# A change to a kernel

A Trainium2 kernel in raw Bass. Each change is traced through the code before it is run; then its result is given, and at the end why.

## The inputs

From the reference program:

~~~python
kernel_name = 'mk_adaln_d2_jaxref_r4_48ee40'
~~~

The reference program's inputs, by name, type and shape:

~~~text
L0_attn_x: float32 [4, 1024, 256]
L0_attn_w_qkv: float32 [768, 256]
L0_attn_w_conv1: float32 [256]
L0_ffn_Wr: float32 [48, 256]
L0_ffn_W1: float32 [48, 4, 256, 256]
L0_ffn_b1: float32 [48, 4, 256]
L0_ffn_W2: float32 [48, 4, 256, 64]
L0_ffn_b2: float32 [48, 4, 64]
L0_c: float32 [4, 256]
L0_wmod: float32 [256, 1536]
L1_attn_Wq: float32 [256, 16, 64]
L1_attn_Wk: float32 [256, 16, 64]
L1_attn_Wv: float32 [256, 16, 64]
L1_attn_Wo: float32 [16, 64, 256]
L1_attn_proj: float32 [64, 64]
L1_attn_W1: float32 [256, 1024]
L1_attn_b1: float32 [1024]
L1_attn_W2: float32 [1024, 256]
L1_attn_b2: float32 [256]
L1_attn_ln1_g: float32 [256]
L1_attn_ln1_b: float32 [256]
L1_attn_ln2_g: float32 [256]
L1_attn_ln2_b: float32 [256]
L1_ffn_W1: float32 [256, 1024]
L1_ffn_b1: float32 [1024]
L1_ffn_quantum_phases: float32 [1024]
L1_ffn_quantum_weights_real: float32 [1024]
L1_ffn_quantum_weights_imag: float32 [1024]
L1_ffn_W2: float32 [1024, 256]
L1_ffn_b2: float32 [256]
L1_c: float32 [4, 256]
L1_wmod: float32 [256, 1536]
~~~

## The kernel

This version passes the check below. Parts that the changes do not touch are left out, as marked.

~~~python
from contextlib import ExitStack
import concourse.bass as bass
from concourse import mybir
ALU = mybir.AluOpType
ACT = mybir.ActivationFunctionType
AX = mybir.AxisListType
F32 = mybir.dt.float32
F32R = mybir.dt.float32r
I32 = mybir.dt.int32
U32 = mybir.dt.uint32
P = 128
B, N, D = 4, 1024, 256
T = B * N
NT = T // P
TB = N // P
KD = D // P
G = 4
GT = G * P
NG = NT // G
E, S, M = 48, 4, 256
KS = D // S
# ... lines 22 to 26 left out
CF = DFF // P
# ... lines 28 to 32 left out
SA, CA, GA, SB, CB, GB = range(6)
# ... lines 34 to 36 left out
class Steps:
    def __init__(self, eng, sem, base=0):
        self.eng, self.sem, self.base, self.n = eng, sem, base, 0
# ... lines 40 to 44 left out
    def sync(self):
        self.eng.wait_ge(self.sem, self.base + self.n)
# ... lines 47 to 51 left out
class Maker:
    def __init__(self, nc, ctx):
        self.nc, self.ctx, self.signals = nc, ctx, []
    def sb(self, name, shape, dt=F32):
        return self.ctx.enter_context(self.nc.sbuf_tensor(name, shape, dt))
    def ps(self, name, shape, dt=F32):
        return self.ctx.enter_context(self.nc.psum_tensor(name, shape, dt))
    def sem(self, name):
        handle = self.nc.alloc_semaphore(name=name)
        self.signals.append(handle)
        return handle
# ... lines 63 to 66 left out
def layer_norm_stats(v, mv_spare, st, mv, var, tiles, x_tile, eps, var_ready):
# ... lines 68 to 74 left out
    v.eng.tensor_scalar(var[:, 0:tiles], mv[:, 0:tiles, 1], eps, None, ALU.add).then_inc(var_ready, 1)
def rsqrt_rows(pool, rstd, var, minus_half, tiles, rstd_ready):
    pool.tensor_tensor(rstd[:, 0:tiles], var[:, 0:tiles], minus_half[:, 0:tiles], ALU.pow).then_inc(rstd_ready, 1)
SHIFT_A, GAIN_A, SHIFT_B, GAIN_B = range(4)
FIRST_TILES, SECOND_TILES, FRONT_UPDATES = 2 * TB, 3 * TB // 2, 2 * G
def front(nc, mk, g, a):
    with ExitStack() as ctx:
# ... lines 82 to 94 left out
        dot, moved, coef, pair = t.sb("dot", [P, NT]), t.sb("moved", [P, NT]), t.sb("coef", [P, NT]), t.sb("pair", [P, 2, NT])
# ... lines 96 to 111 left out
        c_in, w_in, small_in, wmod_in = mk.sem("c_in"), mk.sem("w_in"), mk.sem("small_in"), [mk.sem("wmod_in0"), mk.sem("wmod_in1")]
# ... lines 113 to 137 left out
        with nc.Block() as block:
            @block.sync
            def _(sp):
# ... lines 141 to 143 left out
                weight = [a[f"L{l}_wmod"].rearrange("(k p) n -> p k n", p=P) for l in range(2)]
                sp.dma_start(wmod[:, 0, :, 0:2 * D], weight[0][:, :, 0:2 * D]).then_inc(wmod_in[0], 16)
                for b in range(B):
                    sp.dma_start(g.x[:, b * TB:(b + 1) * TB, :], source[b]).then_inc(x_in[b], 16)
                sp.dma_start(wmod[:, 0, :, 2 * D:], weight[0][:, :, 2 * D:]).then_inc(wmod_rest, 16)
                sp.dma_start(wmod[:, 1], weight[1]).then_inc(wmod_in[1], 16)
# ... lines 150 to 152 left out
                for s in (GA, GB):
                    sp.dma_start(mod[:, :, s, :], g.mod_dram[0].rearrange("b (s d) -> b s d", s=6)[:, s, :].partition_broadcast(P)).then_inc(gate_in, 16)
# ... lines 155 to 163 left out
            def _(act):
                act.dma_start(wqkv[:], a["L0_attn_w_qkv"].rearrange("(j p) c -> p j c", p=P)).then_inc(w_in, 16)
                act.dma_start(wconv[:], a["L0_attn_w_conv1"].rearrange("(j p) -> p j", p=P), allow_slow_non_contiguous=True).then_inc(w_in, 16)
# ... lines 167 to 169 left out
                act.activation(c_exp[:].rearrange("p l k b -> p (l k b)"), C_T, ACT.Exp, scale=-1.0).then_inc(c_exped, 1)
                act.wait_ge(w_turned, 1)
                for i in range(2):
                    act.activation(wT[:, i], wide[:, 2 * i:2 * i + 2, :], ACT.Copy).then_inc(w_copied, 1)
                for u in range(KD * FIRST_TILES // G):
                    n, k = u // KD, u % KD
                    act.wait_ge(x_turned, u + 1)
                    act.activation(xT[:, k, n * GT:(n + 1) * GT], ring[:, u % 2, :], ACT.Copy).then_inc(xT_ready, 1)
                def rows_of(l):
                    act.wait_ge(rows_done, l + 1)
                    act.activation(rows[:, l].rearrange("b s d -> b (s d)"), ring[0:B].rearrange("b i n -> b (i n)"), ACT.Copy).then_inc(rows_copied, 1)
                rows_of(0)
                act.wait_ge(mix_done, 1)
                act.activation(mix[:], mix_ps[0:B, 0:D], ACT.Copy).then_inc(mix_copied, 1)
# ... lines 184 to 189 left out
                act.activation(pair[:, 1, :], dot[:], ACT.Exp).then_inc(score_exp, 1)
                act.wait_ge(mix2_done, 1)
                act.activation(mix[:], mix_ps[0:B, 0:D], ACT.Copy).then_inc(mix_copied, 1)
                act.wait_ge(small_in, 32)
            @block.gpsimd
            def _(pool):
                pool.memset(g.ident[:], 0.0).then_inc(zeroed, 1)
# ... lines 197 to 373 left out
            def _(pe):
# ... lines 375 to 432 left out
                pe.wait_ge(w_in, 32)
# ... lines 434 to 462 left out
                sum_of(ALL, [pair[:].rearrange("p i n -> p (i n)")]).then_inc(all_done, 1)
# ... lines 464 to 474 left out
                for k in range(KD):
                    last = pe.transpose(ATTN[:, k * B:(k + 1) * B], keys[:, k * P:(k + 1) * P], g.ident[0:B, 0:B])
# ... lines 477 to 489 left out
                pe.transpose(PEAK_T, peak[:], g.ident[:]).then_inc(peak_turned, 1)
# ... lines 491 to 496 left out
                sum_of(ALL2, [pair[:].rearrange("p i n -> p (i n)")]).then_inc(all2_done, 1)
# ... lines 498 to 508 left out
RING = 8
TOP = 8
PHASES = 3
EP = E // PHASES
LISTS = P // EP
AHEAD, STARTS, ROUND_SLOTS, COUNTS_AT = 8, (0, 0, 12), (0, 4, 8), (0, 8, 24)
HALF = P // 2
FOLD_SLOT, ELU_SLOT, WAVE_SLOT = 3, 5, 7
def expert_choice(nc, mk, g, a):
    with ExitStack() as ctx:
# ... lines 519 to 525 stand in the diff
        lists = t.sb("lists", [P, PHASES, GT])
        h_dram = nc.dram_tensor("h_dram", (T, D), F32, kind="Internal").ap()
        sums = g.expert_sums
        w_in = [mk.sem(f"w_in{q}") for q in range(RING)]
        mod = g.modb[:].rearrange("p b (s d) -> p b s d", s=6)
# ... lines 531 to 537 stand in the diff
        w_raw = [flat(FOLD_SLOT + i).rearrange("p (k n) -> p k n", k=KD) for i in range(2)]
        w_elu = [flat(ELU_SLOT).rearrange("p (k n) -> p k n", k=KD), flat(ELU_SLOT + 1).rearrange("p (c n) -> p c n", c=CF)]
        w_wave = flat(WAVE_SLOT).rearrange("p (k n) -> p k n", k=KD)
        proj_in, fold_in, elu_w_in, wave_w_in = mk.sem("proj_in"), [mk.sem("fold_in0"), mk.sem("fold_in1")], mk.sem("elu_w_in"), mk.sem("wave_w_in")
        with ExitStack() as c3:
            t = Maker(nc, c3)
            stage = t.sb("logits_rows", [E, 2, GT])
            z, hg = t.sb("z", [P, 2, G, D]), t.sb("hg", [P, 2, G, D])
            hT = t.sb("hT", [P, 2, KD, GT])
            wrT = t.sb("wrT", [P, KD, E])
            st, mv, var, rstd, shift = (t.sb("st1", [P, G, 6]), t.sb("mv1", [P, 2, G, 2]), t.sb("var1", [P, 2, G]), t.sb("rstd1", [P, 2, G]),
                                        t.sb("shift1", [P, 2, G]))
            tp, lp, back = t.ps("tp1", [P, 2, KD, GT]), t.ps("lp1", [P, 2, GT]), t.ps("back1", [P, G, D])
# ... lines 551 to 556 left out
            with nc.Block() as block:
# ... lines 558 to 582 left out
                def _(dve):
# ... lines 584 to 596 left out
                    def logits_copy(n):
# ... lines 598 to 600 left out
                        dve.tensor_copy(stage[:, n % 2, :], lp[0:E, n % 2, :]).then_inc(logits_out, 1)
# ... lines 602 to 613 left out
                def _(act):
# ... lines 615 to 622 left out
                    def modulate(n):
# ... lines 624 to 626 left out
                        for k in range(KD):
                            last = act.activation(hT[:, n % 2, k, :], tp[:, n % 2, k, :], ACT.Identity,
                                                  scale=g.modT[:, GAIN_B, k, n // 2:n // 2 + 1], bias=g.modT[:, SHIFT_B, k, n // 2:n // 2 + 1])
                        last.then_inc(hT_ready, 1)
                    def load_ahead(n):
# ... lines 632 to 637 left out
                        if n == 4:
                            act.dma_start(w_wave, a["L1_ffn_W1"].rearrange("(k p) n -> p k n", p=P)).then_inc(wave_w_in, 16)
                    def rows(n):
# ... lines 641 to 643 left out
                        act.activation(hg[:, n % 2], back[:], ACT.Copy).then_inc(h_ready, 1)
                    act.wait_ge(wrT_done, 1)
                    act.activation(wrT[:], lp[:, 0, 0:KD * E].rearrange("p (k e) -> p k e", k=KD), ACT.Copy).then_inc(wrT_copied, 1)
                    act.activation(b1T[:].rearrange("p (i r) k -> p k i r", i=2),
                                   tp[:, 1, 0, 0:2 * 2 * 2 * E].rearrange("p (k i r) -> p k i r", k=KD, i=2),
                                   ACT.Copy).then_inc(wrT_copied, 1)
# ... lines 650 to 657 left out
                def _(pe):
                    for k in range(KD):
                        pe.transpose(lp[:, 0, k * E:(k + 1) * E], g.wr[:, k * P:(k + 1) * P], g.ident[0:E, 0:E])
                        for i in range(2):
                            last = pe.transpose(tp[:, 1, 0, (2 * k + i) * 2 * E:(2 * k + i + 1) * 2 * E],
                                                g.b1_rows[:, i, k::KD], g.ident[0:2 * E, 0:2 * E])
                    last.then_inc(wrT_done, 1)
                    pe.wait_ge(wrT_copied, 2)
                    def half_logits(n, c):
                        last = pe.matmul(lp[0:E, n % 2, :], wrT[:, c, :], hT[:, n % 2, c, :], start=(c == 0), stop=(c == KD - 1))
                        if c == KD - 1:
                            last.then_inc(logits_done, 1)
                    for n in range(NG):
# ... lines 671 to 673 left out
                        for c in range(KD):
                            for j in range(G):
                                last = pe.transpose(tp[:, n % 2, c, j * P:(j + 1) * P], z[:, n % 2, j, c * P:(c + 1) * P], g.ident[:])
# ... lines 677 to 682 left out
                        for j in range(G):
                            for c in range(KD):
                                last = pe.transpose(back[:, j, c * P:(c + 1) * P], hT[:, n % 2, c, j * P:(j + 1) * P], g.ident[:])
# ... lines 686 to 690 left out
        with ExitStack() as c2:
            t = Maker(nc, c2)
            XG, LEAD = 8, 5
            slot = t.sb("slot", [P, XG, 1], U32)
# ... lines 695 to 705 stand in the diff
            edge_row, edge, stat, pos = t.sb("edge_row", [EP, 2]), t.sb("edge", [P, 2]), t.sb("stat", [P, 3]), t.sb("pos", [P, 7])
            off, shifts, bits_u, bits = t.sb("off", [P, 1], U32), t.sb("shifts", [P, 7], U32), t.sb("bits_u", [P, 7], U32), t.sb("bits", [P, 2, 7])
            rows_i, sign_i, sign = t.sb("rows_i", [P, 1], I32), t.sb("sign_i", [P, 1], I32), t.sb("list_sign", [P, 1])
# ... lines 709 to 717 left out
            GB_, DB_, N_, REM, OFF, ROOM, TAKEN = range(7)
            xg_in = [mk.sem(f"xg_in{q}") for q in range(XG)]
            slot_set, turned, xT_ready, up_done, gelu_done, down_done, y_ready = (
# ... lines 721 to 727 stand in the diff
            fold_out = [mk.sem("fold_out0"), mk.sem("fold_out1")]
            elu_consts, wave_consts, consts_out = mk.sem("elu_consts"), mk.sem("wave_consts_done"), mk.sem("consts_out")
# ... lines 730 to 736 left out
            with nc.Block() as block:
                @block.sync
# ... lines 739 to 744 stand in the diff
                    mod_columns = g.mod_dram[1].rearrange("b (s k p) -> s k p b", s=6, k=KD)
                    for k in range(KD):
                        sp.dma_start(g.gain_col[:, k, :], mod_columns[CB, k], allow_slow_non_contiguous=True).then_inc(cols_in, 16)
                        sp.dma_start(g.shift_col[:, k, :], mod_columns[SB, k], allow_slow_non_contiguous=True).then_inc(cols_in, 16)
# ... lines 749 to 753 left out
                    sp.dma_start(mod[:, :, 0:GB, :], g.mod_dram[1].rearrange("b (s d) -> b s d", s=6)[:, 0:GB, :].partition_broadcast(P)).then_inc(mod_in, 16)
# ... lines 755 to 759 left out
                    for e in range(E - RING):
                        sp.wait_ge(y_biased, e + 1)
                        load_expert(sp, e + RING, e % RING)
                    sp.wait_ge(mod_in, 16)
                @block.gpsimd
                def _(pool):
                    def carry_wait(n):
                        pool.wait_ge(carried, n)
                        pool.tensor_tensor(g.pool_spare[:], g.minus_half[:, 0:1], g.minus_half[:, 0:1],
                                           ALU.add).then_inc(carried, 1)
                    def gather(e):
# ... lines 771 to 777 left out
                        pool.indirect_dma_start(out=xg[:, e % XG, :], out_offset=None, in_=h_dram,
                                                in_offset=bass.IndirectOffsetOnAxis(ap=slot[:, e % XG], axis=0)).then_inc(xg_in[e % XG], 16)
                    steps = iter(range(1, 3 * E))
                    def carry():
                        carry_wait(next(steps))
                    def scatter(e):
                        pool.wait_ge(y_ready, e + 1 + 2)
                        carry()
                        pool.indirect_dma_start(out=sums[e % 2], out_offset=bass.IndirectOffsetOnAxis(ap=slot[:, e % XG], axis=0),
# ... lines 787 to 803 left out
                    pool.sem_inc(carried, 1)
                    pool.sem_inc(y_free, 2)
                    for e in range(LEAD):
                        gather(e)
                    for e in range(E):
                        scatter(e)
                        if e + LEAD < E:
                            gather(e + LEAD)
                        if e:
                            pool.wait_ge(added[(e - 1) % 2], 16 * ((e + 1) // 2))
                            pool.sem_inc(y_free, 1)
                    for done in added:
                        pool.wait_ge(done, 16 * (E // 2))
                @block.scalar
                def _(act):
                    def x_copy(e):
                        act.wait_ge(turned, e + 1)
                        act.activation(xT[:, e % 2], x_ps[:, e % 2, :].rearrange("p (k n) -> p k n", k=KD), ACT.Copy).then_inc(xT_ready, 1)
                    def gelu(e):
                        act.wait_ge(up_done, e + 1)
                        for s in range(S):
                            for c in range(KD):
                                last = act.activation(act_h[:, e % 2, s * KD + c, :], h_ps[:, e % 2, s * KD + c, :], ACT.Gelu,
# ... lines 827 to 835 stand in the diff
                    act.wait_ge(fold_turned, 1)
                    act.wait_ge(blank, 1)
                    for i in range(2):
                        rows = slice(i * DH, (i + 1) * DH)
                        last = act.activation(features[rows, i * MF:(i + 1) * MF], fold_ps[rows, 0:MF], ACT.Copy, scale=DN)
                    last.then_inc(fold_copied, 1)
                    for i in range(2):
                        act.wait_ge(fold_turned, i + 2)
                        act.activation(w_turned[:].rearrange("p c d -> p (c d)"), fold_ps, ACT.Copy).then_inc(fold_copied, 1)
                        act.wait_ge(fold_done, i + 1)
                        act.activation(w_raw[i].rearrange("p k n -> p (k n)"), fold_ps, ACT.Copy).then_inc(fold_ready, 1)
                        act.wait_ge(fold_ready, i + 1)
                        act.dma_start(g.folded[i].rearrange("(k p) n -> p k n", p=P), w_raw[i]).then_inc(fold_out[i], 16)
                    act.wait_ge(elu_consts, 1)
# ... lines 850 to 855 stand in the diff
                    x_copy(0)
                    x_copy(1)
                    gelu(0)
                    x_copy(2)
# ... lines 860 to 872 stand in the diff
                    def rounds(p, first, count):
                        for n in range(first, first + count):
                            cols = slice(n * TOP, (n + 1) * TOP)
                            v(dve.max(top[:, cols], lists[:, p, :]))
                            v(dve.max_index(at[:, cols], top[:, cols], lists[:, p, :]))
                            if n < CAP // TOP - 1:
                                v(dve.match_replace(lists[:, p, :], top[:, cols], lists[:, p, :], LOWEST))
                    def listed(p):
                        dve.sem_inc(found, 1)
                        v(dve.tensor_copy(at_f[:], at[:]))
# ... lines 883 to 890 stand in the diff
                            v.mark(dve.tensor_tensor(to[:, :, 0, :], of[:, :, 0, :], of[:, :, 1, :], ALU.max))
                            v.mark(dve.tensor_tensor(to[:, :, 1, :], of[:, :, 0, :], of[:, :, 1, :], ALU.min))
                            v.sync()
                        dve.sem_inc(sorted_lists, 1)
                    def first_level(p):
                        dve.wait_ge(lists_sent, p + 1)
                        v(dve.tensor_tensor(order[:, 0, :], pick_ps[0:HALF, 1, P:2 * P], kept[:], ALU.max))
                        v(dve.tensor_scalar(order[:, 0, :], order[:, 0, :], sign[0:HALF, :], None, ALU.mult))
                        sort(HALF)
                    def next_level(p, i, rows):
                        dve.wait_ge(pairs_sent, 2 * p + i)
                        v(dve.tensor_copy(kept[0:rows, :], pick_ps[0:rows, 0, 0:P]))
                        v(dve.scalar_tensor_tensor(order[0:rows, 0, :], pick_ps[0:rows, 0, P:2 * P], -1.0, kept[0:rows, :], ALU.mult, ALU.max))
# ... lines 904 to 913 left out
                    def counts(p):
                        dve.wait_ge(edge_sent, p + 1)
                        v.mark(dve.tensor_copy(edge[:, 0:1], pick_ps[:, 0, 0:1]))
                        v.mark(dve.tensor_scalar(edge[:, 1:2], pick_ps[:, 0, 1:2], -1.0, None, ALU.mult))
# ... lines 918 to 922 left out
                    def placed(p):
# ... lines 924 to 927 left out
                        v.mark(dve.tensor_copy(pos[:, 0:3], pick_ps[:, 0, 4:7]))
                        v.mark(dve.tensor_scalar(col(REM), pick_ps[:, 0, 8:9], -1.0, float(CAP), ALU.mult, ALU.add))
# ... lines 930 to 937 left out
                        v.mark(dve.tensor_tensor(bits_u[:], off[:].to_broadcast([P, 7]), shifts[:], ALU.logical_shift_right))
# ... lines 939 to 956 left out
                    def indices(p):
                        dve.wait_ge(gathered, p + 1)
                        v(dve.tensor_copy(index[:, p * EP:(p + 1) * EP], pick_ps[:, 1, 0:EP]))
                        dve.sem_inc(indexed, 1)
                    def weights(p):
                        dve.wait_ge(weighed, p + 1)
                        v(dve.reciprocal(inv[:], pick_ps[:, 0, 32:32 + EP]))
                        v(dve.tensor_tensor(weight[:, p * EP:(p + 1) * EP], pick_ps[:, 0, 16:16 + EP], inv[:], ALU.mult))
# ... lines 965 to 971 stand in the diff
                    v(dve.memset(stat[:, 2:3], 1.0))
                    for i in range(2):
                        v(dve.tensor_copy(picks[:, i, :].rearrange("p (q e) -> p q e", e=EP), of_pair(g.ident[:], i)))
# ... lines 975 to 998 left out
                    for e in range(E):
# ... lines 1000 to 1032 left out
                def _(pe):
                    def turn_top(p):
                        pe.wait_ge(found, p + 1)
                        pe.wait_ge(picked, 1)
                        pe.matmul(pick_ps[0:HALF, 0, 0:P], picks[:, 0, :], top[:], start=True, stop=True)
                        pe.transpose(pick_ps[:, 1, 0:P], top[:], g.ident[:]).then_inc(top_turned, 1)
                    def send_lists(p):
                        pe.wait_ge(topT_ready, p + 1)
                        pe.matmul(pick_ps[0:HALF, 1, P:2 * P], topT[:], g.flip[:], start=True, stop=True).then_inc(lists_sent, 1)
                    def send_pairs(p, i, rows):
                        pe.wait_ge(sorted_lists, 2 * p + i)
                        for x in range(2):
                            last = pe.matmul(pick_ps[0:rows // 2, 0, x * P:(x + 1) * P], picks[0:rows, x, 0:rows // 2], order[0:rows, 1, :],
                                             start=True, stop=True)
                        last.then_inc(pairs_sent, 1)
                    def send_edge(p):
                        pe.wait_ge(edged, p + 1)
                        pe.matmul(pick_ps[:, 0, 0:2], same[0:EP, :], edge_row[:], start=True, stop=True).then_inc(edge_sent, 1)
                    def rank(p):
# ... lines 1052 to 1054 left out
                        pe.matmul(pick_ps[:, 0, 4:7], before[:], stat[:], start=True, stop=True)
                        pe.matmul(pick_ps[:, 0, 8:9], same[:], stat[:, 0:1], start=True, stop=True).then_inc(ranked, 1)
                    def join_indices(p):
                        pe.wait_ge(shifted, p + 1)
                        pe.matmul(pick_ps[:, 1, 0:EP], moved[:, 1, :], by_expert[:], start=True, stop=True).then_inc(gathered, 1)
                    def join_weights(p):
                        pe.wait_ge(valued, p + 1)
                        pe.matmul(pick_ps[:, 0, 16:16 + EP], moved_w[:, 1, :], by_expert[:], start=True, stop=True)
                        pe.matmul(pick_ps[:, 0, 32:32 + EP], g.ones[:], by_total[:], start=True, stop=True).then_inc(weighed, 1)
                    def turn(e):
                        pe.wait_ge(xg_in[e % XG], 16 * (e // XG + 1))
                        for k in range(KD):
# ... lines 1067 to 1073 stand in the diff
                                for k in range(KD):
                                    last = pe.matmul(h_ps[:, e % 2, s * KD + c, :], w1[:, e % RING, s, k, c::KD], xT[:, e % 2, k, :],
                                                     start=(k == 0), stop=(k == KD - 1))
                        last.then_inc(up_done, 1)
                    def down(e):
# ... lines 1079 to 1090 stand in the diff
                    folded_w = fold_ps.rearrange("p (k n) -> p k n", k=KD)
                    for i in range(2):
                        pe.wait_ge(fold_in[i], 16)
# ... lines 1094 to 1096 left out
                        for c in range(CH):
                            for k in range(KD):
                                last = pe.transpose(turned_w[:, c, k * P:(k + 1) * P], w_raw[i][:, k, c * P:(c + 1) * P], g.ident[:])
# ... lines 1100 to 1109 left out
                    for c in range(CF):
                        for k in range(KD):
                            pe.matmul(fold_ps[:, c:c + 1], w_elu[0][:, k, c * P:(c + 1) * P], g.ln1_col[:, 1, k:k + 1],
                                      start=(k == 0), stop=(k == KD - 1))
                    pe.wait_ge(w2_summed, CF - 1)
                    pe.matmul(fold_ps[:, 512:512 + D], g.ones[:], w2_part[:], start=True, stop=True).then_inc(elu_consts, 1)
# ... lines 1116 to 1123 stand in the diff
                    send_pairs(0, 1, HALF)
                    send_pairs(0, 2, 2 * EP)
                    send_edge(0)
# ... lines 1127 to 1130 left out
                    pe.wait_ge(consts_out, 1)
                    up(0)
                    turn(1)
                    for e in range(E):
                        if e + 1 < E:
# ... lines 1136 to 1141 stand in the diff
                            if e == COUNTS_AT[p] - 3:
                                send_lists(p)
                            if e == COUNTS_AT[p] - 2:
                                send_pairs(p, 1, HALF)
# ... lines 1146 to 1150 left out
                                rank(p)
                            if e == COUNTS_AT[p] + 3:
                                join_indices(p)
# ... lines 1154 to 1159 stand in the diff
TURN_STEP = G - 2
def split_products(pe, out, x, w, cols, start, stop):
    pe.matmul(out, x[0], w[0][:, cols], start=start, stop=False)
    pe.matmul(out, x[0], w[1][:, cols], start=False, stop=False)
    return pe.matmul(out, x[1], w[0][:, cols], start=False, stop=stop)
def project_tile(pe, out, hT, w, j):
    for half in range(2):
        cols = slice(half * 512, (half + 1) * 512)
        for k in range(KD):
            x = [part[:, k, j * P:(j + 1) * P] for part in hT]
            last = split_products(pe, out[:, cols], x, [part[:, k, :] for part in w], cols, k == 0, k == KD - 1)
# ... lines 1171 to 1182 left out
def performer_keys(nc, mk, g, a, f):
    use, order = key_ring_order()
    with ExitStack() as ctx:
# ... lines 1186 to 1194 left out
        acc, ring = t.ps("k_acc", [P, KD, HD]), t.ps("k_ring", [P, 2, HD])
# ... lines 1196 to 1199 left out
        w_in, w_high, w_low = mk.sem("kw_in"), mk.sem("kw_high"), mk.sem("kw_low")
# ... lines 1201 to 1204 left out
        peak_part, carried, peak_all, neg_ready, exp_done = (mk.sem("k_peak_part"), mk.sem("k_carried"), mk.sem("k_peak_all"),
# ... lines 1206 to 1211 left out
        with nc.Block() as block:
            @block.sync
            def _(sp):
# ... lines 1215 to 1225 left out
                sp.dma_start(raw[0], a["L1_attn_Wk"].rearrange("(k p) h d -> p k (h d)", p=P)).then_inc(w_in, 16)
                sp.dma_start(raw[1], f.folded[0].rearrange("(k p) n -> p k n", p=P)).then_inc(w_in, 16)
# ... lines 1228 to 1243 left out
            def _(pool):
# ... lines 1245 to 1247 left out
                def peak_of(n):
                    pool.wait_ge(peak_part, n + 1)
                    pool.tensor_tensor(g.pool_spare[:], tile_peak[:], tile_peak[:], ALU.add).then_inc(carried, 1)
                    pool.partition_all_reduce(g.pool_max[:], tile_peak[:], P, bass.bass_isa.ReduceOp.max).then_inc(peak_all, 1)
# ... lines 1252 to 1269 left out
            def _(dve):
# ... lines 1271 to 1284 left out
                def rows(n):
# ... lines 1286 to 1292 left out
                    dve.tensor_tensor(h, h, mod[:, b:b + 1, SA, :].to_broadcast([P, G, D]), ALU.add).then_inc(h_ready, 1)
# ... lines 1294 to 1304 left out
                def shift(i):
                    n, j = i // G, i % G
                    ps = slot(use["dash", i])
# ... lines 1308 to 1310 left out
                    dve.tensor_tensor(dash[:, n % 2, j, :].rearrange("p (h m) -> p h m", h=H), ps.rearrange("p (h m) -> p h m", h=H),
                                      half_diag[:, j, :].unsqueeze(2).to_broadcast([P, H, MF]), ALU.subtract).then_inc(shifted, 1)
# ... lines 1313 to 1389 left out
            def _(act):
# ... lines 1391 to 1399 left out
                def square(i):
# ... lines 1401 to 1403 left out
                    act.activation(squares[:, i % 2, :], slot(use["key", i]), ACT.Square, scale=0.5 ** 0.5 * DN).then_inc(squared, 1)
# ... lines 1405 to 1412 left out
                act.wait_ge(w_in, 32)
                for i in range(2):
                    act.activation(w[i][0][:], raw[i], ACT.Copy).then_inc(w_high, 1)
# ... lines 1416 to 1427 left out
                for i in range(2):
                    act.wait_ge(w_low, 2)
                    act.activation(w[i][0][:], next_raw[i], ACT.Copy).then_inc(w_high, 1)
            @block.tensor
            def _(pe):
# ... lines 1433 to 1454 left out
                def sums(n, j, k):
# ... lines 1456 to 1459 left out
                    for half in range(2):
                        cols = slice(half * 512, (half + 1) * 512)
# ... lines 1462 to 1465 left out
                def total(n):
# ... lines 1467 to 1469 left out
                    for half in range(2):
                        cols = slice(half * 512, (half + 1) * 512)
# ... lines 1472 to 1509 left out
def performer_queries(nc, mk, g, a, f):
    use, order = query_ring_order()
    with ExitStack() as ctx:
# ... lines 1513 to 1540 left out
        with nc.Block() as block:
            @block.sync
            def _(sp):
# ... lines 1544 to 1549 left out
                for b in range(B):
                    sp.dma_start(mod[:, b, SA, :], a["L1_attn_ln2_b"].partition_broadcast(P)).then_inc(ln2_b_in, 16)
                for n in (1, 0, 2):
                    load(n)
                sp.dma_start(mod[:, :, GB, :], g.mod_dram[1].rearrange("b (s d) -> b s d", s=6)[:, GB, :].partition_broadcast(P)).then_inc(gate_in, 16)
# ... lines 1555 to 1571 left out
            def _(dve):
# ... lines 1573 to 1586 left out
                def shift(i):
                    ps = by_head(slot(use["dash", i]))
# ... lines 1589 to 1635 left out
            def _(act):
                def turned_high(n):
                    act.wait_ge(turned, n)
                    act.activation(hT[0][:, n % 2], slot(use["turn", n]).rearrange("p (k n) -> p k n", k=KD), ACT.Copy).then_inc(turn_high, 1)
                def square(i):
# ... lines 1641 to 1643 left out
                    act.activation(squares, slot(use["query", i]), ACT.Square, scale=0.5 ** 0.5 * DN).then_inc(squared, 1)
# ... lines 1645 to 1647 left out
                def cross(i):
# ... lines 1649 to 1651 left out
                    act.activation(qnT[:, i % 2], turn_ps[:], ACT.Copy).then_inc(crossed_out, 1)
                def spread(b):
# ... lines 1654 to 1656 left out
                    act.activation(kv[DH:P, :, MF:P], shaped[DH:P, :, MF:P], ACT.Copy).then_inc(kv_ready, 1)
                def combined(b):
                    for half in range(2):
                        act.wait_ge(kv_out_done, 2 * b + half + 1)
                        act.activation(kv_out(b)[:, half * CH // 2:(half + 1) * CH // 2, :],
                                       slot(use["out", 2 * b + half]).rearrange("p (c d) -> p c d", c=CH // 2), ACT.Copy).then_inc(kv_out_ready, 1)
# ... lines 1663 to 1787 left out
def networks(nc, mk, g, a, y_dram, out):
# ... lines 1789 to 1791 left out
    use = ring_order()
# ... lines 1793 to 1796 left out
    with ExitStack() as ctx:
# ... lines 1798 to 1800 left out
        back, base = mod[:, :, SB, :], (mod[:, :, CB, :], mod[:, :, GA, :])
# ... lines 1802 to 1808 left out
        w2 = [(t.sb(f"ff_w2_hi{i}", [P, CF, D], F32R), t.sb(f"ff_w2_lo{i}", [P, CF, D], F32R)) for i in range(2)]
# ... lines 1810 to 1822 left out
        bank = lambda n, p: down[:, (PAIRS * n + p) % BANKS]
# ... lines 1824 to 1830 left out
        vec_in, b2_in = mk.sem("ff_vec_in"), mk.sem("ff_b2_in")
# ... lines 1832 to 1843 left out
        with nc.Block() as block:
            @block.sync
            def _(sp):
# ... lines 1847 to 1855 left out
                for i, name in enumerate(("ln1_g", "ln1_b", "b2", "ln2_g")):
                    sp.dma_start(vec[:, i, :], a[f"L1_attn_{name}"].partition_broadcast(P)).then_inc(vec_in, 16)
                sp.dma_start(b2[:, 0, :], a["L1_ffn_b2"].partition_broadcast(P)).then_inc(b2_in, 16)
# ... lines 1859 to 1872 left out
            def _(act):
                def weights_high(i):
                    act.wait_ge(raw_in, 16 * (i + 1))
                    act.activation(w1[i][0][:], raw[:], ACT.Copy).then_inc(high_done, 1)
                def weights2_high(i):
                    act.wait_ge(raw2_in, 16 * (i + 1))
                    act.activation(w2[i][0][:], raw2[:], ACT.Copy).then_inc(high2_done, 1)
                def high_part(m):
# ... lines 1881 to 1883 left out
                    act.activation(hid_hi[:, m % PARTS, :], hid[:, m % WHOLES, :], ACT.Copy).then_inc(part_high, 1)
# ... lines 1885 to 1892 left out
                def turned_high(n):
                    for i in range(KD):
                        scale = ln1_col[:, 0, i:i + 1] if is_elu(n) else gain_col[:, i, batch(n):batch(n) + 1]
                        act.wait_ge(full, turn_use(n, i) + 1)
                        act.activation(rowsT[0][:, n % 2, i, :], slot(turn_use(n, i)), ACT.Copy, scale=scale).then_inc(turn_high, 1)
# ... lines 1898 to 1922 left out
                for n in range(ITEMS):
                    if n == NG:
                        act.wait_ge(angles, 1)
                        act.activation(wav[:, SINE, :], part[:, 0, :], ACT.Sin, scale=FULL)
                        act.activation(wav[:, COSINE, :], part[:, 1, :], ACT.Sin, scale=FULL).then_inc(sines, 1)
# ... lines 1928 to 1954 left out
            def _(pool):
# ... lines 1956 to 1967 left out
                def shift_x(n):
# ... lines 1969 to 1971 left out
                    pool.tensor_tensor(x, x, b2_gate[:, batch(n):batch(n) + 1, :].to_broadcast([P, G, D]), ALU.add).then_inc(x_shifted, 1)
                def add_to_x(n, p):
# ... lines 1974 to 1976 left out
                    pool.tensor_tensor(x, x, back[:, 2 * p:2 * p + 2, :], ALU.add).then_inc(x_ready, 1)
                row_power(0)
                row_power(1)
                for n in range(ITEMS):
                    for c in range(CF):
                        low_part(n * CF + c)
                        if n == 0 and c == 5:
                            pool.wait_ge(b2_in, 16)
                            pool.tensor_tensor(b2_gate, gate, b2[:].to_broadcast([P, B, D]), ALU.mult).then_inc(b2_gated, 1)
# ... lines 1986 to 1998 left out
            def _(dve):
# ... lines 2000 to 2012 left out
                def turned_low(n):
                    for i in range(KD):
                        scale = ln1_col[:, 0, i:i + 1] if is_elu(n) else gain_col[:, i, batch(n):batch(n) + 1]
# ... lines 2016 to 2021 left out
                def weights2_low(i):
                    dve.wait_ge(high2_done, i + 1)
                    dve.tensor_tensor(w2[i][1][:], raw2[:], w2[i][0][:].bitcast(F32), ALU.subtract).then_inc(low2_done, 1)
# ... lines 2025 to 2186 left out
            def _(pe):
# ... lines 2188 to 2198 left out
                def up(n, c):
# ... lines 2200 to 2204 left out
                    for d in range(KD):
                        cols = slice(c * P, (c + 1) * P)
# ... lines 2207 to 2243 left out
        mk = Maker(nc, ctx)
# ... lines 2245 to 2247 left out
        g.ident, g.flip, g.ones = mk.sb("ident", [P, P]), mk.sb("flip", [P, P]), mk.sb("ones", [P, P])
# ... lines 2249 to 2251 left out
        g.gain_col, g.shift_col = mk.sb("ff_gain_col", [P, KD, B]), mk.sb("ff_shift_col", [P, KD, B])
# ... lines 2253 to 2285 left out
~~~

## The check

Each version is built for the chip and then run in the instruction-level simulator with its race detector on. The run must end, and the outputs must be finite and agree with the reference within bounds. A version can fail by a data race, a semaphore race, a deadlock, NaN or inf, wrong values, a read of memory that it has not written, or a refusal by the build. The simulator fills memory that was never written with NaN and refuses most reads of bytes that still belong to an earlier tile.

## Change 1, to the kernel above

~~~diff
--- before.py
+++ after.py
@@ -519,7 +519,7 @@
         t = Maker(nc, ctx)
         w1 = t.sb("w1", [P, RING, S, KD, M])
         w2 = t.sb("w2", [P, RING, S, KD, KS])
-        b2_rows = t.sb("b2_rows", [P, RING, D])
+        b2_rows, b2T = t.sb("b2_rows", [E, D]), t.sb("b2T", [P, KD, E])
         b1T = t.sb("b1T", [P, E * S, KD])
         index = t.sb("index", [P, E], U32)
         weight = t.sb("weight", [P, E])
@@ -531,7 +531,6 @@
         def load_expert(eng, e, q):
             eng.dma_start(w1[:, q], a["L0_ffn_W1"][bass.ds(e, 1)].rearrange("a s (p k) m -> p (a s) k m", k=KD)).then_inc(w_in[q], 16)
             eng.dma_start(w2[:, q], a["L0_ffn_W2"][bass.ds(e, 1)].rearrange("a s (p k) n -> p (a s) k n", k=KD)).then_inc(w_in[q], 16)
-            eng.dma_start(b2_rows[:, q, :], a["L0_ffn_b2"][bass.ds(e, 1)].rearrange("a s n -> (a s n)").partition_broadcast(P)).then_inc(w_in[q], 16)
         lists_in = [mk.sem("lists_in0"), mk.sem("lists_in1")]
         proj2 = t.sb("proj2", [MF, 2, DH])
         flat = lambda q: w1[:, q].rearrange("p s k m -> p (s k m)")
@@ -695,11 +694,11 @@
             xg = t.sb("xg", [P, XG, D])
             xT = t.sb("xT", [P, 2, KD, P])
             act_h = t.sb("act_h", [P, 2, S * KD, P])
-            y, biased_y = t.sb("y", [P, 2, D]), t.sb("biased_y", [P, 2, D])
+            y, yT = t.sb("y", [P, 2, D]), t.sb("yT", [P, 2, KD, P])
             x_ps = t.ps("x_ps", [P, 2, D])
             h_ps = t.ps("h_ps", [P, 2, S * KD, P])
-            y_ps = t.ps("y_ps", [P, 2, D])
-            pick_ps = t.ps("pick_ps", [P, 2, 512])
+            yT_ps, y_ps = t.ps("yT_ps", [P, KD, P]), t.ps("y_ps", [P, D])
+            pick_ps = t.ps("pick_ps", [P, 2, 2 * P])
             fold_ps = h_ps[:].rearrange("p q c n -> p (q c n)")
             top, at, at_f = t.sb("top", [P, CAP]), t.sb("at", [P, CAP], U32), t.sb("at_f", [P, CAP])
             picks, topT, order, kept = t.sb("picks", [P, 2, HALF]), t.sb("topT", [P, HALF]), t.sb("order", [HALF, 2, P]), t.sb("kept", [HALF, P])
@@ -721,7 +720,8 @@
                 mk.sem("slot_set"), mk.sem("xg_turned"), mk.sem("xT_ready"), mk.sem("up_done"),
                 mk.sem("gelu_done"), mk.sem("down_done"), mk.sem("y_ready"))
             added = [mk.sem("added_even"), mk.sem("added_odd")]
-            carried, y_free, y_biased = mk.sem("pool_carried"), mk.sem("y_free"), mk.sem("y_biased")
+            carried, y_free, y_biased, y_back = mk.sem("pool_carried"), mk.sem("y_free"), mk.sem("y_biased"), mk.sem("y_back")
+            b2_in = mk.sem("b2_in")
             mod_in, cols_in, w2_summed = mk.sem("mod1_in"), mk.sem("cols_in"), mk.sem("w2_summed")
             fold_turned, fold_copied, fold_done, fold_ready, blank = (
                 mk.sem("fold_turned"), mk.sem("fold_copied"), mk.sem("fold_done"), mk.sem("fold_ready"), mk.sem("features_blank"))
@@ -739,6 +739,7 @@
                 def _(sp):
                     for e in range(FOLD_SLOT):
                         load_expert(sp, e, e)
+                    sp.dma_start(b2_rows[:], a["L0_ffn_b2"].rearrange("e s n -> e (s n)")).then_inc(b2_in, 16)
                     sp.dma_start(g.b1_elu[:], columns(a["L1_attn_b1"]), allow_slow_non_contiguous=True).then_inc(cols_in, 16)
                     for i, name in enumerate(("ln1_g", "ln1_b")):
                         sp.dma_start(g.ln1_col[:, i, :], columns(a[f"L1_attn_{name}"]), allow_slow_non_contiguous=True).then_inc(cols_in, 16)
@@ -827,9 +828,9 @@
                                                       bias=b1T[:, e * S + s, c:c + 1])
                         last.then_inc(gelu_done, 1)
                     def weigh(e):
-                        act.wait_ge(y_biased, e + 1)
+                        act.wait_ge(y_back, e + 1)
                         act.wait_ge(y_free, e + 1)
-                        act.activation(y[:, e % 2, :], biased_y[:, e % 2, :], ACT.Copy, scale=weight[:, e:e + 1]).then_inc(y_ready, 1)
+                        act.activation(y[:, e % 2, :], y_ps[:], ACT.Copy, scale=weight[:, e:e + 1]).then_inc(y_ready, 1)
                     def exps(p):
                         act.wait_ge(edge_ready, p + 1)
                         act.activation(ex[:], top[:], ACT.Exp, bias=edge[:, 1:2]).then_inc(top_exp, 1)
@@ -850,6 +851,7 @@
                     act.activation(g.elu_const[:], fold_ps[:, 0:CF], ACT.Copy)
                     act.activation(g.w2_sum[:], fold_ps[:, 512:512 + D], ACT.Copy)
                     act.wait_ge(wave_consts, 1)
+                    act.activation(b2T[:], fold_ps[:, 1536:1536 + KD * E].rearrange("p (k e) -> p k e", k=KD), ACT.Copy)
                     act.activation(g.wave_const[:].rearrange("p c b -> p (c b)"), fold_ps[:, 1024:1024 + CF * B], ACT.Copy).then_inc(consts_out, 1)
                     exps(0)
                     act.sem_inc(y_ready, 2)
@@ -860,13 +862,15 @@
                     for e in range(E):
                         if e + 1 < E:
                             gelu(e + 1)
-                        weigh(e)
+                        if e:
+                            weigh(e - 1)
                         if e + 3 < E:
                             x_copy(e + 3)
                         if e == COUNTS_AT[1]:
                             exps(1)
                         if e == COUNTS_AT[2]:
                             exps(2)
+                    weigh(E - 1)
                 @block.vector
                 def _(dve):
                     v = Steps(dve, own)
@@ -883,8 +887,8 @@
                     def turn_back(p):
                         dve.wait_ge(top_turned, p + 1)
                         v(dve.tensor_copy(topT[:].rearrange("p (q e) -> p q e", e=EP), of_pair(pick_ps[:, 1, 0:P], 1)))
+                        v(dve.tensor_copy(kept[:], pick_ps[0:HALF, 0, 0:P]))
                         dve.sem_inc(topT_ready, 1)
-                        v(dve.tensor_copy(kept[:], pick_ps[0:HALF, 0, 0:P]))
                     def sort(rows):
                         for i in range(7):
                             of, to = (order[0:rows, (i + x) % 2, :].rearrange("e (b i j) -> e b i j", i=2, j=P >> (i + 1)) for x in range(2))
@@ -965,7 +969,9 @@
                     def add(e):
                         dve.wait_ge(down_done, e + 1)
                         dve.wait_ge(y_ready, e + 1)
-                        dve.tensor_tensor(biased_y[:, e % 2, :], y_ps[:, e % 2, :], b2_rows[:, e % RING, :], ALU.add).then_inc(y_biased, 1)
+                        if e == 0:
+                            dve.wait_ge(consts_out, 1)
+                        dve.tensor_tensor(yT[:, e % 2], yT_ps[:], b2T[:, :, e:e + 1].to_broadcast([P, KD, P]), ALU.add).then_inc(y_biased, 1)
                     v(dve.tensor_reduce(by_expert[:], g.ident[:].rearrange("p (n e) -> p e n", e=EP), AX.X, ALU.add))
                     v(dve.tensor_copy(same[:].rearrange("p (n e) -> p n e", e=EP), by_expert[:].unsqueeze(1).to_broadcast([P, LISTS, EP])))
                     dve.sem_inc(same_ready, 1)
@@ -1067,7 +1073,7 @@
                             last = pe.transpose(x_ps[:, e % 2, k * P:(k + 1) * P], xg[:, e % XG, k::KD], g.ident[:])
                         last.then_inc(turned, 1)
                     def up(e):
-                        pe.wait_ge(w_in[e % RING], 48 * (e // RING + 1))
+                        pe.wait_ge(w_in[e % RING], 32 * (e // RING + 1))
                         pe.wait_ge(xT_ready, e + 1)
                         for s in range(S):
                             for c in range(KD):
@@ -1079,12 +1085,19 @@
                         pe.wait_ge(gelu_done, e + 1)
                         if e:
                             pe.wait_ge(y_biased, e)
-                        for s in range(S):
-                            cols = slice(s * KS, (s + 1) * KS)
+                        for pair in range(S // 2):
                             for c in range(KD):
-                                last = pe.matmul(y_ps[:, e % 2, cols], act_h[:, e % 2, s * KD + c, :], w2[:, e % RING, s, c, :],
-                                                 start=(c == 0), stop=(c == KD - 1))
+                                for i in range(2):
+                                    s = 2 * pair + i
+                                    last = pe.matmul(yT_ps[i * KS:(i + 1) * KS, pair, :], w2[:, e % RING, s, c, :], act_h[:, e % 2, s * KD + c, :],
+                                                     start=(c == 0), stop=(c == KD - 1))
                         last.then_inc(down_done, 1)
+                    def back(e):
+                        pe.wait_ge(y_biased, e + 1)
+                        pe.wait_ge(y_ready, e + 2)
+                        for k in range(KD):
+                            last = pe.transpose(y_ps[:, k * P:(k + 1) * P], yT[:, e % 2, k, :], g.ident[:])
+                        last.then_inc(y_back, 1)
                     pe.wait_ge(proj_in, 32)
                     pe.transpose(fold_ps[:, 0:MF], proj2[:].rearrange("m i d -> m (i d)"), g.ident[0:MF, 0:MF]).then_inc(fold_turned, 1)
                     turned_w = fold_ps.rearrange("p (c d) -> p c d", c=CH)
@@ -1116,8 +1129,11 @@
                     pe.wait_ge(wave_w_in, 16)
                     for c in range(CF):
                         for k in range(KD):
-                            last = pe.matmul(fold_ps[:, 1024 + c * B:1024 + (c + 1) * B], w_wave[:, k, c * P:(c + 1) * P], g.shift_col[:, k, :],
-                                             start=(k == 0), stop=(k == KD - 1))
+                            pe.matmul(fold_ps[:, 1024 + c * B:1024 + (c + 1) * B], w_wave[:, k, c * P:(c + 1) * P], g.shift_col[:, k, :],
+                                      start=(k == 0), stop=(k == KD - 1))
+                    pe.wait_ge(b2_in, 16)
+                    for k in range(KD):
+                        last = pe.transpose(fold_ps[:, 1536 + k * E:1536 + (k + 1) * E], b2_rows[:, k * P:(k + 1) * P], g.ident[0:E, 0:E])
                     last.then_inc(wave_consts, 1)
                     turn_top(0)
                     send_lists(0)
@@ -1136,6 +1152,8 @@
                             up(e + 1)
                         if e + 2 < E:
                             turn(e + 2)
+                        if e:
+                            back(e - 1)
                         for p in range(1, PHASES):
                             if e == COUNTS_AT[p] - 4:
                                 turn_top(p)
@@ -1154,6 +1172,7 @@
                             if e == COUNTS_AT[p] + 5:
                                 join_weights(p)
                         down(e)
+                    back(E - 1)
         mk.clear_signals()
 KV_RING = 3
 Q_AHEAD = 2
~~~

### Trace

1. The hunks, in the diff's order.
- `b2_rows` becomes [48,256]; new `b2T` is [P,2,48]. The third DMA of `load_expert` goes, so `w_in` gains 32 per expert instead of 48.
- `biased_y` becomes `yT` [P,2,2,128]. `y_ps` shrinks to [P,256], `yT_ps` [P,2,128] is new, and `pick_ps` goes from [P,2,512] to [P,2,256].
- New semaphores `y_back` and `b2_in`, and one new sync DMA into `b2_rows`.
- `weigh` reads `y_ps` after `y_back`; ACT copies `b2T` from `fold_ps` 1536:1632; `weigh` runs one trip later.
- `turn_back` copies `kept` before raising `topT_ready`.
- `add` writes `yT`, with a wait on `consts_out` at e = 0.
- `up` waits for 32; `down` has swapped operands; `back` is new; the b2 transposes are added; `back(e - 1)` enters the PE loop.

2. Space. PSUM before: x_ps 2 KiB, h_ps 8, y_ps 2, pick_ps 4, which is 8 banks. After: 2, 8, 1, 1 and 2 KiB. With each tensor in its own bank(s) that is 1+4+1+1+1 = 8, exactly full. Packed tightly it is 7, and yT_ps and y_ps would share a bank, so `down(e)` could write it while ACT reads `y_ps` in `weigh(e-1)`. The printed lines do not show the allocator's padding. Halving `pick_ps` is needed only if tensors take whole banks, so separate banks are the likelier layout; some doubt stays. SBUF shrinks: `b2_rows` drops from 8 KiB to 1 KiB and `b2T` adds 384 bytes.

3. Values of `down`. Stationary `w2[:, q, s, c, :]` is [128,64], moving `act_h` is [128,128], output [64,128] at partition 0 or 64. Channel s*64+j lands at partition (s%2)*64+j, block s//2, so d = k*128+p. `b2T[p,k,e]` comes from transposing `b2_rows[:, k*P:(k+1)*P]`, giving b2[e, k*128+p]: the same map. `back` puts block k in columns k*128 onward, so row order is restored.

4. Do the interleaved groups spoil each other? For one pair the order is c0/i0, c0/i1, c1/i0, c1/i1, with i0 in quadrants 0-1 and i1 in 2-3. The Trainium skill's PSUM page says a starting matmul clears bits over the bank times the quadrants written only, so i1's start leaves i0's bits. Pair 1 starts after pair 0 is complete, and cleared bits leave data alone. Closed.

5. Setup of `b2T`. Sync DMA adds 16 to `b2_in`; PE waits 16, then transposes into columns 1536-1631, bank 3 of `h_ps`. Earlier whole-`fold_ps` traffic ended before the elu columns could be written, since the ACT copy is one instruction over all four banks. The exact wait is in the left-out lines. ACT reads after `wave_consts`, incremented by the last transpose, which covers the wave matmuls in issue order. The `b2T` copy has no increment of its own; `consts_out` hangs on the next ACT instruction. ACT is a strict FIFO, and `modulate` hands over k = 0 the same way by `last.then_inc`. `up(0)` waits on `consts_out` before reusing the banks, and `add(0)` before reading `b2T`.

6. Weights. `up(e)` waits 32*(e//8+1); e = 0 gives 32, e = 8 gives 64, e = 47 gives 192, and each slot gets six loads of 32. Reload e+8 waits `y_biased` e+1, which follows `down(e)`. Equal.

7. `yT`, `yT_ps`, `y_ps`. `y_ready` begins at 2 and is e+3 after `weigh(e)`.
- `back(0)`: `y_biased` 1, `y_ready` 2, met by the seed.
- `add(2)` writes yT slot 0 and waits `y_ready` 3, so `weigh(0)` and therefore `back(0)` are over.
- `back(20)` waits 22, so `weigh(19)` has read `y_ps`.
- `down(20)` waits `y_biased` 20, so `add(19)` has read `yT_ps`.
- `back(47)` waits 48 and 49; `weigh(47)` brings `y_ready` to 50, what `scatter(47)` asks for.

8. Moving `weigh` removed a guard: who frees `act_h[(e+1)%2]` before `gelu(e+1)`? Before, `weigh(e-1)` had seen `add(e-1)`. Now `weigh(e-2)` proves only `back(e-2)`, which PE issues before `down(e-1)`. However `gelu(e+1)` waits `up_done` e+2, and `up(e+1)` follows `down(e-1)` on PE; the skill's TensorE page has matmuls complete in program order. So that line frees it. Similarly `xT` for `x_copy(e+3)` is freed by `gelu(e+1)` having seen `up_done` e+2.

9. Progress. PE trip e: up(e+1) needs x_copy(e+1), from ACT trip e-2; back(e-1) needs add(e-1) and weigh(e-2), the latter from ACT trip e-1. That trip needs gelu(e), fed by up(e) of PE trip e-1, and `y_free` e-1. Pool gives that after `scatter(e-3)`, which needs weigh(e-3). `exps(1)` sits after x_copy(11), needing turn(11) of PE trip 9, as before. No cycle is visible; the DVE loop body is left out.

10. `pick_ps` halves now share one bank, so PE writing one half while DVE reads the other is a conflict.
- `send_lists` waits `topT_ready`, now after `kept`'s read. `v(...)` syncs it.
- `first_level` and `next_level` read before `sort` raises `sorted_lists`, which gates `send_pairs`.
- `send_edge` waits `edged`; `placed` reads its columns after `ranked`, before the shifting that feeds `shifted`.
- `join_weights` writes half 0 after `valued`, while `indices` reads half 1 after `gathered`. If `valued` is raised before `indices(p)` reads, these meet. The lines raising `valued` and ordering the calls are left out. For p = 1, 2 PE puts two trips between the joins, with `back` needing an `add` in between; for p = 0 the order is unseen.

11. Operands. `add` has one PSUM input and one SBUF broadcast; `weigh` reads PSUM on ACT with a [P,1] scale; transposes take fp32 SBUF. `pick_ps` columns reach 2P = 256 exactly. All legal.

12. Forecast. Values, counts and handshakes hold. The riskiest new access is DVE and PE in the single `pick_ps` bank; the printed case is ordered by the moved `topT_ready`, while `indices` against `join_weights` hangs on unseen lines. A pass is likelier, with a bank race as the main alternative.

Verdict before the run: it passes the check (chance of passing: 73 in 100).

### Result

The version passed the check. It also gave the right result on a Trainium2 chip.

## Why change 1 passed

A near version failed with a data race:

~~~text
PsumBankConflict: PSUM bank conflict (core 0): Activation READ(y_ps) and the earlier PE WRITE(y_ps) both use PSUM bank 5, partitions 0-31, and nothing orders them: the earlier instruction is PE instruction #542 and engine Activation is only synchronized with PE instructions through #535.
Prior Instruction I-4254 :  PE Matmult out=[dt.float32@y_ps_set+128:[[512, 64], [1, 128]]] in=[dt.float32@act_h_set+1664:[[2048, 128], [1, 128]], dt.float32@w2_set+832:[[4096, 128], [1, 64]]] start_tensor_calc=False stop_tensor_calc=True tile_size=(128, 64) tile_position=(0, 0) 
[cut]
~~~

From that version to this one:

~~~diff
--- before.py
+++ after.py
@@ -698,7 +698,6 @@
             x_ps = t.ps("x_ps", [P, 2, D])
             h_ps = t.ps("h_ps", [P, 2, S * KD, P])
-            both_ps = t.ps("y_ps", [P, 2, D])
-            yT_ps, y_ps = both_ps[:, 0].rearrange("p (k n) -> p k n", k=KD), both_ps[:, 1]
-            pick_ps = t.ps("pick_ps", [P, 2, 512])
+            yT_ps, y_ps = t.ps("yT_ps", [P, KD, P]), t.ps("y_ps", [P, D])
+            pick_ps = t.ps("pick_ps", [P, 2, 2 * P])
             fold_ps = h_ps[:].rearrange("p q c n -> p (q c n)")
             top, at, at_f = t.sb("top", [P, CAP]), t.sb("at", [P, CAP], U32), t.sb("at_f", [P, CAP])
@@ -832,5 +831,5 @@
                         act.wait_ge(y_back, e + 1)
                         act.wait_ge(y_free, e + 1)
-                        act.activation(y[:, e % 2, :], y_ps, ACT.Copy, scale=weight[:, e:e + 1]).then_inc(y_ready, 1)
+                        act.activation(y[:, e % 2, :], y_ps[:], ACT.Copy, scale=weight[:, e:e + 1]).then_inc(y_ready, 1)
                     def exps(p):
                         act.wait_ge(edge_ready, p + 1)
@@ -889,6 +888,6 @@
                         dve.wait_ge(top_turned, p + 1)
                         v(dve.tensor_copy(topT[:].rearrange("p (q e) -> p q e", e=EP), of_pair(pick_ps[:, 1, 0:P], 1)))
+                        v(dve.tensor_copy(kept[:], pick_ps[0:HALF, 0, 0:P]))
                         dve.sem_inc(topT_ready, 1)
-                        v(dve.tensor_copy(kept[:], pick_ps[0:HALF, 0, 0:P]))
                     def sort(rows):
                         for i in range(7):
@@ -973,5 +972,5 @@
                         if e == 0:
                             dve.wait_ge(consts_out, 1)
-                        dve.tensor_tensor(yT[:, e % 2], yT_ps, b2T[:, :, e:e + 1].to_broadcast([P, KD, P]), ALU.add).then_inc(y_biased, 1)
+                        dve.tensor_tensor(yT[:, e % 2], yT_ps[:], b2T[:, :, e:e + 1].to_broadcast([P, KD, P]), ALU.add).then_inc(y_biased, 1)
                     v(dve.tensor_reduce(by_expert[:], g.ident[:].rearrange("p (n e) -> p e n", e=EP), AX.X, ALU.add))
                     v(dve.tensor_copy(same[:].rearrange("p (n e) -> p n e", e=EP), by_expert[:].unsqueeze(1).to_broadcast([P, LISTS, EP])))
~~~

The easiest place to break is PSUM. `down(e)` writes `yT_ps` while ACT may still be reading `y_ps` in `weigh(e-1)`: `down(e)` itself waits only for `gelu_done` e+1 and `y_biased` e, and `back(e-1)` just before it waits for `y_ready` e+1, which `weigh(e-2)` reaches; none of these covers that read. Separate tensors, `t.ps("yT_ps", [P, KD, P]), t.ps("y_ps", [P, D])`, keep the two in different banks.

The near version made both names halves of one 2 KiB `both_ps`. Its message shows a PE matmul with output [64,128] at offset 128 of `y_ps_set`, so the second block of the `yT_ps` half, against an Activation read of the other half in bank 5. ACT had synchronized with PE only through #535, and the write was #542. The PSUM page of the Trainium skill states the rule: two engines must not meet in one bank and quadrant, even at disjoint columns.

Room for the extra bank comes from halving `pick_ps` to one bank. That in turn needs `kept`'s read before `dve.sem_inc(topT_ready, 1)`, since `send_lists` then writes the bank `kept` reads. That second conflict was not run. `y_ps` itself is guarded by `pe.wait_ge(y_ready, e + 2)` in `back`: `back(20)` needs 22, reached by `weigh(19)`.

The trace in hindsight. The forecast was right. Step 2 named the deciding risk, `down(e)` against ACT's read in `weigh(e-1)`, and step 10 the moved `topT_ready`. Step 2 left bank placement as a likelihood; the clean run, with the near version's conflict, settles that the two tensors do not share a bank in a way that conflicts. Step 5 gives a false reason in "since the ACT copy is one instruction over all four banks": one instruction's width does not order it against PE. The needed wait is in left-out lines, as the step itself adds. Steps 9 and 10 rested on left-out DVE lines; the pass closes the deadlock doubt and, for the checker, `indices` against `join_weights`.

To carry over. When a PSUM tensor is split or shrunk, list which engines then touch each bank, and check that a wait orders every pair on different engines, even where their columns are disjoint.
